# A change to a kernel

A Trainium2 kernel in raw Bass. Each change is traced through the code before it is run; then its result is given, and at the end why.

## The inputs

The reference program's inputs, by name, type and shape:

~~~text
x: float32 [32, 128, 256]
ctx_1024: float32 [32, 128, 256]
g_xattn: float32 [1]
g_ffn: float32 [1]
L0_xattn_Wi: float32 [256, 256]
L0_xattn_bi: float32 [256]
L0_xattn_Wg: float32 [256, 256]
L0_xattn_bg: float32 [256]
L0_xattn_A: float32 [256, 256]
L0_xattn_Bm: float32 [256, 256]
L0_xattn_Wo: float32 [256, 256]
L0_xattn_bo: float32 [256]
L0_xattn_decay: float32 [1, 16, 1]
L0_ffn_w_shared_in: float32 [256, 512]
L0_ffn_w_shared_out: float32 [256, 256]
L0_ffn_w1_shared: float32 [256, 512]
L0_ffn_w2: float32 [8, 256, 256]
L0_ffn_w_gate: float32 [256, 8]
L0_ffn_gate_bias: float32 [8]
~~~

## The kernel

This version passes the check below. Parts that the changes do not touch are left out, as marked.

~~~python
from contextlib import ExitStack
import concourse.bass as bass
from concourse import mybir
F32 = mybir.dt.float32
F32R = mybir.dt.float32r
F16 = mybir.dt.float16
U32 = mybir.dt.uint32
I32 = mybir.dt.int32
ALU = mybir.AluOpType
ACT = mybir.ActivationFunctionType
AX_X = mybir.AxisListType.X
P = 128
B, S, D = 32, 128, 256
KC = D // P
# ... lines 15 to 17 left out
STEPS = 8
HALVES = 2
J = STEPS // HALVES
TOK = STEPS * B
# ... lines 22 to 24 left out
PSCALE = 256.0
# ... lines 26 to 30 left out
def gated_layer(nc, x, ctx_in, g_xattn, g_ffn, Wi, bi, Wg, bg, A, Bm, Wo, bo, decay,
                w_shared_in, w_shared_out, w1_shared, w2, w_gate, gate_bias, out):
    with ExitStack() as stack:
        def sb(name, shape, dt=F32):
            return stack.enter_context(nc.sbuf_tensor(name, shape, dt))
# ... lines 36 to 39 left out
        def sem(name):
            return stack.enter_context(nc.semaphore(name))
        x_tiles = x.rearrange("b (u j s) d -> u b j (s d)", j=J, s=HALVES)
        c_tiles = ctx_in.rearrange("b (u t) (k i r) -> u i b (t k) r", t=STEPS, k=KC, i=BLOCKS)
        o_tiles = out.rearrange("b (u j s) d -> u b j (s d)", j=J, s=HALVES)
        raw_sq = {n: sb(f"raw_{n}", [P, KC, D]) for n in ("Wi", "Wg", "Bm", "A", "Wo", "so")}
        raw_wide = {n: sb(f"raw_{n}", [P, KC, 2 * D]) for n in ("sh", "w1")}
        raw_wgate = sb("raw_wgate", [P, KC, E])
        cols = sb("cols", [P, 4])
# ... lines 49 to 55 stand in the diff
        for n in ("sh", "w1"):
            split[n] = (sb(f"{n}_hi", [P, KC, 2 * D], F16), sb(f"{n}_lo", [P, KC, 2 * D], F16))
        split["w2"] = (sb("w2_hi", [P, KC, E, D], F16), sb("w2_lo", [P, KC, E, D], F16))
        wgate_s = sb("wgate_s", [P, KC, 2 * E], F16)
        raw_w2 = [sb(f"raw_w2_{e}", [P, KC, D]) for e in range(E)]
        squares = {n: sb(f"squares_{n}", [P, KC, 2 * D]) for n in ("sh", "w1")}
        ones = sb("ones", [P, P])
# ... lines 63 to 76 left out
        a16 = (sb("a16_hi", [P, KC, D], F16), sb("a16_lo", [P, KC, D], F16))
        bm_bias = sb("bm_bias", [P, KC, TOK])
# ... lines 79 to 85 left out
        bo_all = sb("bo_all", [P, D])
        bo_fold = sb("bo_fold", [P, D])
# ... lines 88 to 91 left out
        x_sb = two("x_sb", [P, HALVES * D])
        c_sb = two("c_sb", [P, STEPS * KC, 32])
        c_turned = sb("c_turned", [P, STEPS * KC, B])
        xr_sb = two("xr_sb", [P, HALVES * D])
        xn1 = one("xn1", [P, HALVES, D])
        c2 = one("c2", [P, KC, B, STEPS + 1])
        r = two("r", [P, KC, B, STEPS + 1])
        ret = one("ret", [P, KC, TOK])
        ret_s = [(sb("ret_hi", [P, KC, TOK], F32R), sb("ret_lo", [P, KC, TOK], F32R))] * 2
# ... lines 101 to 107 stand in the diff
        u_lo = two("u_lo", [P, KC, B], F16)
        u_full = two("u_full", [P, KC, B])
        x1 = two("x1", [P, HALVES, D])
        xn2 = one("xn2", [P, HALVES, D])
        xn2_s = [(sb("xn2_hi", [P, KC, TOK], F16), sb("xn2_lo", [P, KC, TOK], F16))] * 2
        sil_s = sb("sil_s", [P, KC, TOK])
        sil_w = sb("sil_w", [P, KC, TOK])
        hs = sb("hs", [P, KC, TOK])
        hid = sb("hid", [P, KC, TOK])
        hs_s = (sb("hs_hi", [P, KC, TOK], F16), sb("hs_lo", [P, KC, TOK], F16))
        hid_s = [(sb(f"hid_hi{n}", [P, KC, TOK], F16), sb(f"hid_lo{n}", [P, KC, TOK], F16)) for n in range(2)]
        acc = two("acc", [P, HALVES, D])
# ... lines 120 to 149 left out
        rec = [stack.enter_context(nc.psum_tensor(f"rec{n}", [P, KC, TOK], F32)) for n in range(2)]
        bank = [stack.enter_context(nc.psum_tensor(f"bank{n}", [P, 512], F32)) for n in range(6)]
# ... lines 152 to 159 left out
        setup_dve = sem("setup_dve")
        setup_act = sem("setup_act")
        wide_hi = sem("wide_hi")
        wide_lo = sem("wide_lo")
        ffn2_hi = sem("ffn2_hi")
        so_split = sem("so_split")
        w2_lo = sem("w2_lo")
        wmax_ready, wsum_done, scale_chain, squares_ready, bound_root, scaled = (
            sem(n) for n in ("wmax_ready", "wsum_done", "scale_chain", "squares_ready", "bound_root", "scaled"))
        ln1_stats, ln1_aggr, ln1_var, ln1_rstd, ln1_shift, xn1_ready = (sem(n) for n in ("ln1_stats", "ln1_aggr", "ln1_var", "ln1_rstd", "ln1_shift", "xn1_ready"))
# ... lines 170 to 176 stand in the diff
        uh_ready = [sem(f"uh_ready{t}") for t in range(STEPS)]
        uf_ready = sem("uf_ready")
        ul_ready = [sem(f"ul_ready{t}") for t in range(STEPS)]
        sum_done = [sem(f"sum_done{t}") for t in range(STEPS)]
        st_ready = [sem(f"st_ready{t}") for t in range(STEPS)]
        st_hi, st_lo = sem("st_hi_ready"), sem("st_lo_ready")
        wo_bias = sem("wo_bias")
# ... lines 184 to 210 left out
        def flat(t3):
            return t3.rearrange("p a b -> p (a b)")
        class Static:
            static = True
            def n(self, m):
                return m + 1
# ... lines 217 to 224 left out
            def has(self, m):
                return 0 <= m < TILES
# ... lines 227 to 236 left out
            def n(self, m):
                return self.kept(("n", m), self.reg * 2 + (m + 1))
# ... lines 239 to 246 left out
            def has(self, m):
                return True
# ... lines 249 to 261 left out
        first = Static()
# ... lines 263 to 324 left out
        def _(pe):
            def transposed(dst, src):
                for kr in range(KC):
                    for kc in range(KC):
                        last = pe.transpose(dst[:, kc * D + kr * P:kc * D + (kr + 1) * P],
                                            src[:, kr, kc * P:(kc + 1) * P], ident[:, :])
                return last
            def composed(dst, right):
                for kc in range(KC):
                    for mk in range(KC):
                        last = pe.matmul(dst[:, kc * D:(kc + 1) * D], raw_sq["Wi"][:, mk, kc * P:(kc + 1) * P],
                                         right[:, mk, :], start=(kc == 0 and mk == 0), stop=(mk == KC - 1),
                                         skip_group_check=True)
                return last
            def feature_product(dst, n, acts, start, col=0, done=None):
                w_hi, w_lo = split[n]
                a_hi, a_lo = acts
                first = start
                for oc in range(KC):
                    o = dst[:, oc * TOK:(oc + 1) * TOK]
                    at = slice(col + oc * P, col + (oc + 1) * P)
                    for kc in range(KC):
                        for w, a in ((w_hi, a_hi), (w_hi, a_lo), (w_lo, a_hi)):
                            last = pe.matmul(o, w[:, kc, at], a[:, kc, :], start=first,
                                             stop=(kc == KC - 1 and w is w_lo), skip_group_check=True)
                            first = False
                return last
            def token_product(dst, w, acts, s, start):
                a_hi, a_lo = acts
                first = start
                for kc in range(KC):
                    for a, part in ((a_hi, 0), (a_hi, 1), (a_lo, 0)):
                        last = pe.matmul(dst, a[:, kc, s * P:(s + 1) * P], w(part, kc), start=first,
                                         stop=(kc == KC - 1 and a is a_lo), skip_group_check=True)
                        first = False
                return last
            def recurrence(i, t, k):
                if not k.has(i):
                    return
                o = step_of(rec[i % 2], t)
                pe.wait_ge(uh_ready[t], k.n(i))
                for oc in range(KC):
                    for kc in range(KC):
                        for w in a16:
                            pe.matmul(o[:, oc, :], w[:, kc, oc * P:(oc + 1) * P], u_hi[t % 2][:, kc, :],
                                      start=False, stop=False, skip_group_check=True)
                pe.wait_ge(ul_ready[t], k.n(i))
                for oc in range(KC):
                    for kc in range(KC):
                        last = pe.matmul(o[:, oc, :], a16[0][:, kc, oc * P:(oc + 1) * P], u_lo[t % 2][:, kc, :],
                                         start=False, stop=(kc == KC - 1), skip_group_check=True)
                last.then_inc(sum_done[t], 1)
            def pair(n, m, k):
# ... lines 378 to 380 left out
                last = token_product(bank[B_PAIR[n]][:, :],
                                     lambda part, kc: split["w2"][part][:, kc, 2 * q:2 * q + 2, :].rearrange("p e c -> p (e c)"),
# ... lines 383 to 387 left out
            def x_transposed(a, k):
# ... lines 389 to 393 left out
                for s in range(HALVES):
                    for kc in range(KC):
                        last = pe.transpose(bank[B_TX][:, kc * TOK + s * P:kc * TOK + (s + 1) * P],
                                            xn1[a % 2][:, s, kc * P:(kc + 1) * P], ident[:, :])
                last.then_inc(tx_done, 1)
            def x1_transposed(c, k):
# ... lines 400 to 404 left out
                for s in range(HALVES):
                    for kc in range(KC):
                        last = pe.transpose(bank[B_T2][:, kc * TOK + s * P:kc * TOK + (s + 1) * P],
                                            xn2[c % 2][:, s, kc * P:(kc + 1) * P], ident[:, :])
                last.then_inc(t2_done, 1)
            def inp_product(a, k):
# ... lines 411 to 416 left out
                feature_product(bank[B_INP], "inp", ret_s[a % 2], True).then_inc(inp_done, 1)
            def gate_product(a, k):
# ... lines 419 to 422 left out
                feature_product(bank[B_GATE], "gate", ret_s[a % 2], True).then_inc(gate_done, 1)
            def addend_bm(a, k):
                if not k.has(a):
                    return
                pe.wait_ge(bias_in, k.n(a))
                rec_flat = flat(rec[a % 2][:, :, :])
                feature_product(rec_flat, "bm", ret_s[a % 2], False).then_inc(bm_done, 1)
# ... lines 430 to 438 stand in the diff
                pe.matmul(flat(rec[0][:, :, :])[:, at], ident[:, :], ident[:, :], start=(n == 0),
                          stop=(n == WARMUP - 1), skip_group_check=True)
            pe.wait_ge(load["Wi"], 16)
            transposed(bank[3], raw_sq["Wi"]).then_inc(setup_pe, 1)
            pe.wait_ge(load["Wg"], 16)
            transposed(bank[4], raw_sq["Wg"]).then_inc(setup_pe, 1)
            pe.wait_ge(load["Bm"], 16)
            transposed(bank[5], raw_sq["Bm"]).then_inc(setup_pe, 1)
            x_transposed(0, first)
            pe.wait_ge(setup_act, 3)
            composed(flat(rec[1][:, :, :]), WgT).then_inc(setup_pe, 1)
            pe.wait_ge(setup_dve, 2)
            inp_product(0, first)
            pe.wait_ge(load["biases"], BIASES)
            pe.wait_ge(setup_act, 4)
            for n, m in enumerate((WgT, BmT)):
                for oc in range(KC):
                    for mk in range(KC):
                        last = pe.matmul(bank[4][:, n * KC + oc:n * KC + oc + 1], m[:, mk, oc * P:(oc + 1) * P],
                                         cols[:, mk:mk + 1], start=(n == 0 and oc == 0 and mk == 0),
                                         stop=(mk == KC - 1), skip_group_check=True)
            last.then_inc(setup_pe, 1)
            pe.wait_ge(setup_dve, 3)
# ... lines 462 to 464 left out
            composed(flat(rec[1][:, :, :]), BmT).then_inc(setup_pe, 1)
            x_transposed(1, first)
            pe.wait_ge(load["Wo"], 16)
            pe.wait_ge(setup_dve, 6)
            for kr in range(KC):
                for kc in range(KC):
# ... lines 471 to 480 stand in the diff
            gate_product(1, first)
            recurrence(0, 2, first)
            recurrence(0, 3, first)
            addend_bm(1, first)
            recurrence(0, 4, first)
            x_transposed(2, first)
# ... lines 487 to 492 left out
            for n, at in (("sh", bank[0]), ("w1", bank[5])):
                for kc in range(KC):
                    last = pe.matmul(at[:, :], ones[:, :], squares[n][:, kc, :], start=(kc == 0), stop=(kc == KC - 1),
                                     skip_group_check=True)
# ... lines 497 to 500 left out
            def iteration(i, k):
                a, c, d, e = i + 1, i - 1, i - 2, i - 3
                ahead = k.static and i == 1
                recurrence(i, 0, k)
                if ahead:
# ... lines 506 to 518 left out
                if k.has(c):
# ... lines 520 to 522 left out
                    for s in range(HALVES):
                        last = token_product(bank[B_WO][:, s * D:(s + 1) * D],
                                             lambda part, kc: split["wo"][part][:, kc, :], st_s[c % 2], s, False)
# ... lines 526 to 533 left out
                if ahead:
                    addend_bm(a, k)
                if k.has(d):
# ... lines 537 to 540 left out
                    for s in range(HALVES):
                        last = token_product(bank[B_SO][:, s * D:(s + 1) * D],
                                             lambda part, kc: split["so"][part][:, kc, :], hs_s, s, s == 0)
# ... lines 544 to 551 left out
                if ahead:
# ... lines 553 to 559 left out
                if not ahead:
# ... lines 561 to 563 left out
                if ahead:
# ... lines 565 to 571 left out
                if not ahead:
                    x1_transposed(c, k)
                recurrence(i, 5, k)
                if ahead:
                    kept_warm(2)
                    x1_transposed(c, k)
                if k.has(d):
                    if k.has(a):
                        pe.wait_ge(inp_ready, k.n(a))
# ... lines 581 to 589 left out
                if ahead:
                    kept_warm(2)
                if k.has(c):
# ... lines 593 to 596 left out
                    feature_product(bank[B_SHA], "sh", xn2_s[c % 2], True)
                    if k.has(d):
                        pe.wait_ge(pair_used[1], k.n(d))
                    feature_product(bank[B_SHB], "sh", xn2_s[c % 2], True, col=D).then_inc(sh_done, 1)
                    if k.has(a):
                        pe.wait_ge(gt_ready, k.n(a))
                    elif k.has(e):
                        pe.wait_ge(pair_used[5], k.n(e))
                    for s in range(HALVES):
                        for kc in range(KC):
                            for v in xn2_s[c % 2]:
                                last = pe.matmul(bank[B_LG][:, s * 2 * E:(s + 1) * 2 * E], v[:, kc, s * P:(s + 1) * P],
                                                 wgate_s[:, kc, :], start=(s == 0 and kc == 0 and v is xn2_s[c % 2][0]),
                                                 stop=(kc == KC - 1 and v is xn2_s[c % 2][1]), skip_group_check=True)
                    last.then_inc(lg_done, 1)
                recurrence(i, 7, k)
                if not ahead:
                    addend_a(a, k)
                if k.has(c):
# ... lines 616 to 621 left out
                    feature_product(bank[B_W1A], "w1", xn2_s[c % 2], True)
                    if k.has(d):
                        pe.wait_ge(pair_used[4], k.n(d))
                    feature_product(bank[B_W1B], "w1", xn2_s[c % 2], True, col=D).then_inc(w1_done, 1)
            run(pe, iteration)
        @block.scalar
        def _(act):
            def tanh_step(i, t, k):
                if k.has(i):
# ... lines 631 to 633 left out
                    act.activation(step_of(state[i % 2], t), step_of(rec[i % 2], t), ACT.Tanh,
                                   scale=1.0 / PSCALE).then_inc(st_ready[t], 1)
            def context_squares(a, k):
# ... lines 637 to 639 left out
                if k.has(a - 1):
                    act.wait_ge(r_ready, k.n(a - 1))
                    act.copy(c2[a % 2][:, :, :, 0], r[(a - 1) % 2][:, :, :, STEPS])
                for kc in range(KC):
                    last = act.activation(c2[a % 2][:, kc, :, 1:STEPS + 1],
                                          c_turned[:, :, :].rearrange("p (t k) b -> p k b t", k=KC)[:, kc], ACT.Square)
                last.then_inc(c2_ready, 1)
            def bias_set(a, k):
                if not k.has(a):
                    return
# ... lines 650 to 656 stand in the diff
            def wo_preset(c, k):
# ... lines 658 to 664 stand in the diff
                         bo_fold[:, :].unsqueeze(1).to_broadcast([P, HALVES, D])).then_inc(wo_bias, 1)
            def ret_high(a, k):
                if not k.has(a):
                    return
                act.wait_ge(ret_ready, k.n(a))
                if k.has(a - 1):
                    act.wait_ge(bm_done, k.n(a - 1))
                act.copy(flat(ret_s[a % 2][0][:, :, :]), flat(ret[a % 2][:, :, :])).then_inc(ret_hi, 1)
            def inp_biased(a, k):
# ... lines 674 to 676 left out
                if k.has(a - 1):
                    act.wait_ge(cn_ready, k.n(a - 1))
                for kc in range(KC):
                    last = act.activation(inp[a % 2][:, kc, :], bank[B_INP][:, kc * TOK:(kc + 1) * TOK],
                                          ACT.Identity, bias=cols[:, kc:kc + 1])
                last.then_inc(inp_ready, 1)
            def gate_tanh(a, k):
                if not k.has(a):
                    return
                act.wait_ge(gate_done, k.n(a))
                if k.has(a - 2):
                    act.wait_ge(uh_ready[STEPS - 1], k.n(a - 2))
                for kc in range(KC):
# ... lines 690 to 702 stand in the diff
                act.wait_ge(ln1_shift, k.n(f))
                if k.has(f - 1):
                    act.wait_ge(tx_done, k.n(f - 1))
                for s in range(HALVES):
                    last = act.activation(xn1[f % 2][:, s, :], x_sb[f % 2][:, s * D:(s + 1) * D], ACT.Identity,
                                          bias=nr1[f % 2][:, s:s + 1], scale=rs1[f % 2][:, s:s + 1])
                last.then_inc(xn1_ready, 1)
# ... lines 710 to 719 left out
            def w2_high(e):
                act.wait_ge(load["w2"], 16 * E)
                act.wait_ge(scale_chain, 15)
                act.mul(raw_w2[e][:, :, :], raw_w2[e][:, :, :], scale[:, W2:W2 + 1]).then_inc(scaled, 1)
                act.wait_ge(scaled, e + 4)
                act.copy(split["w2"][0][:, :, e, :], raw_w2[e][:, :, :]).then_inc(ffn2_hi, 1)
            act.wait_ge(consts, 1)
            act.activation(tgf[:, :], minus_half[:, 0:1], ACT.Silu).then_inc(setup_act, 1)
# ... lines 728 to 730 left out
            act.copy(flat(split["inp"][0][:, :, :]), bank[3][:, :]).then_inc(setup_act, 1)
            act.wait_ge(setup_pe, 2)
            act.copy(flat(WgT[:, :, :]), bank[4][:, :]).then_inc(setup_act, 1)
            act.wait_ge(setup_pe, 3)
            act.mul(flat(BmT[:, :, :]), bank[5][:, :], PSCALE).then_inc(setup_act, 1)
            ret_high(0, first)
            act.wait_ge(setup_pe, 4)
            act.copy(flat(split["gate"][0][:, :, :]), flat(rec[1][:, :, :])).then_inc(setup_act, 1)
            x_normalised(1, first)
            act.wait_ge(load["biases"], BIASES)
            inp_biased(0, first)
            bias_set(0, first)
# ... lines 743 to 751 stand in the diff
            bias_set(1, first)
            ret_high(1, first)
            act.wait_ge(load["small"], SMALL)
            act.activation(tgx[:, :], gx[:, :], ACT.Tanh)
            act.wait_ge(setup_act, 1)
            act.activation(tgf[:, :], gf[:, :], ACT.Tanh).then_inc(setup_act, 1)
            tanh_step(0, 0, first)
            act.wait_ge(load["sh"], 16)
            act.activation(flat(squares["sh"][:, :, :]), flat(raw_wide["sh"][:, :, :]), ACT.Square).then_inc(squares_ready, 1)
            tanh_step(0, 1, first)
            inp_biased(1, first)
            act.wait_ge(load["w1"], 16)
            act.activation(flat(squares["w1"][:, :, :]), flat(raw_wide["w1"][:, :, :]), ACT.Square).then_inc(squares_ready, 1)
# ... lines 765 to 771 stand in the diff
            tanh_step(0, 5, first)
            act.wait_ge(scale_chain, 7)
            act.mul(flat(raw_wide["sh"][:, :, :]), flat(raw_wide["sh"][:, :, :]), scale[:, SH:SH + 1]).then_inc(scaled, 1)
            act.wait_ge(scaled, 1)
            act.copy(flat(split["sh"][0][:, :, :]), flat(raw_wide["sh"][:, :, :])).then_inc(wide_hi, 1)
            tanh_step(0, 6, first)
            ret_high(2, first)
            act.wait_ge(setup_pe, 8)
            act.wait_ge(setup_act, 9)
            act.mul(flat(split["wo"][0][:, :, :]), bank[4][:, :], fold[:, 0:1]).then_inc(setup_act, 1)
            tanh_step(0, 7, first)
            act.wait_ge(load["so"], 16)
            act.mul(flat(split["so"][0][:, :, :]), flat(raw_sq["so"][:, :, :]), fold[:, 1:2]).then_inc(ffn2_hi, 1)
            act.wait_ge(load["wgate"], 16)
            act.wait_ge(setup_dve, 1)
            act.mul(flat(raw_wgate[:, :, :]), flat(raw_wgate[:, :, :]), scale[:, WGATE:WGATE + 1]).then_inc(scaled, 1)
            act.mul(flat(raw_wide["w1"][:, :, :]), flat(raw_wide["w1"][:, :, :]), scale[:, W1:W1 + 1]).then_inc(scaled, 1)
            act.wait_ge(scaled, 2)
            act.copy(wgate_s[:, :, 0:E], raw_wgate[:, :, :]).then_inc(wide_hi, 1)
            act.wait_ge(scaled, 3)
            act.copy(flat(split["w1"][0][:, :, :]), flat(raw_wide["w1"][:, :, :])).then_inc(wide_hi, 1)
            def iteration(i, k):
                a, c, d, f = i + 1, i - 1, i - 2, i + 2
                ahead = k.static and i == 1
                if k.has(c):
# ... lines 797 to 799 left out
                    act.copy(flat(st_s[c % 2][0][:, :, :]), flat(state[c % 2][:, :, :])).then_inc(st_hi, 1)
                tanh_step(i, 0, k)
                if ahead:
                    inp_biased(a, k)
                if k.has(d):
# ... lines 805 to 811 left out
                    act.copy(flat(hs_s[0][:, :, :]), flat(hs[:, :, :])).then_inc(hs_hi, 1)
                wo_preset(c, k)
                tanh_step(i, 1, k)
                if ahead:
                    gate_tanh(a, k)
                context_squares(f, k)
                bias_set(a, k)
                if k.has(d):
                    act.wait_ge(hid_ready, k.n(d))
                    if k.has(d - 2):
                        act.wait_ge(pair_done[E - 1], k.n(d - 2))
                    act.copy(flat(hid_s[d % 2][0][:, :, :]), flat(hid[:, :, :])).then_inc(hid_hi, 1)
                if ahead:
# ... lines 825 to 832 stand in the diff
                    act.wait_ge(ld_ready, k.n(d))
                    if k.has(d - 1):
                        act.wait_ge(numden, k.n(d - 1))
                    act.activation(flat(lt[:, :, :]), flat(ld[:, :, :]), ACT.Tanh, scale=0.5).then_inc(lt_ready, 1)
                if ahead:
                    w2_high(2)
                tanh_step(i, 3, k)
                if not ahead:
                    x1_normalised(c, k)
                if ahead:
                    w2_high(3)
                tanh_step(i, 4, k)
                if ahead:
                    x1_normalised(c, k)
                if not ahead:
                    inp_biased(a, k)
                    gate_tanh(a, k)
                if ahead:
                    w2_high(4)
                tanh_step(i, 5, k)
                if k.has(c):
                    act.wait_ge(t2_done, k.n(c))
# ... lines 855 to 862 stand in the diff
                x_normalised(f, k)
                if ahead:
                    w2_high(6)
                tanh_step(i, 7, k)
                if k.has(c):
                    act.wait_ge(sh_done, k.n(c))
                    if k.has(c - 1):
                        act.wait_ge(hs_ready, k.n(c - 1))
                    act.activation(flat(sil_s[:, :, :]), bank[B_SHA][:, :], ACT.Silu, scale=in_un[:, 0:1]).then_inc(sil_s_ready, 1)
                if ahead:
# ... lines 873 to 875 left out
        def _(dve):
            def low(n, whole, hi, signal):
                dve.tensor_tensor(n, whole, hi.bitcast(F32), ALU.subtract).then_inc(signal, 1)
# ... lines 879 to 887 left out
            def power_scales(lo, hi, n):
# ... lines 889 to 895 left out
                dve.tensor_scalar(scale[:, cols], scale[:, cols], HEADROOM, None, ALU.mult).then_inc(scale_chain, 1)
                dve.wait_ge(scale_chain, n + 4)
                dve.reciprocal(unscale[:, cols], scale[:, cols]).then_inc(scale_chain, 1)
            def gated_state(i, t, k):
# ... lines 900 to 905 left out
                old, gate = step_of(state[i % 2], t), step_of(gt[m % 2], t_next)
                if t_next == 0:
                    dve.wait_ge(gt_ready, k.n(m))
                dve.wait_ge(st_ready[t], k.n(i))
                dve.scalar_tensor_tensor(out=u_hi[p][:, :, :], in0=gate, scalar=1.0, in1=old,
                                         op0=ALU.add, op1=ALU.mult).then_inc(uh_ready[t_next], 1)
                dve.scalar_tensor_tensor(out=u_full[p][:, :, :], in0=gate, scalar=1.0, in1=old,
                                         op0=ALU.add, op1=ALU.mult).then_inc(uf_ready, 1)
                dve.wait_ge(uf_ready, k.steps(m, t_next))
                dve.tensor_tensor(u_lo[p][:, :, :], u_full[p][:, :, :], u_hi[p][:, :, :],
                                  ALU.subtract).then_inc(ul_ready[t_next], 1)
            def add_pair(n, m, k):
# ... lines 918 to 925 left out
                dve.scalar_tensor_tensor(out=o, in0=bank[B_PAIR[n]][:, 0:D], scalar=wts[m % 2][:, s, 2 * q:2 * q + 1],
                                         in1=o, op0=ALU.mult, op1=ALU.add).then_inc(pair_half, 1)
                dve.wait_ge(pair_half, k.pairs(m, n))
                dve.scalar_tensor_tensor(out=o, in0=bank[B_PAIR[n]][:, D:2 * D], scalar=wts[m % 2][:, s, 2 * q + 1:2 * q + 2],
                                         in1=o, op0=ALU.mult, op1=ALU.add).then_inc(pair_used[n], 1)
# ... lines 931 to 937 left out
            def scanned(a, k):
# ... lines 939 to 941 left out
                dve.tensor_tensor_scan(r[a % 2][:, :, :, :].rearrange("p c b t -> p (c b t)"),
                                       dmask[:, :, :, :].rearrange("p c b t -> p (c b t)"),
                                       c2[a % 2][:, :, :, :].rearrange("p c b t -> p (c b t)"),
                                       0.0, ALU.mult, ALU.add).then_inc(r_ready, 1)
            def retained(a, k):
# ... lines 947 to 952 left out
                for kc in range(KC):
                    last = dve.tensor_tensor(halves(ret[a % 2][:, kc, :]), halves(bank[B_TX][:, kc * TOK:(kc + 1) * TOK]),
                                             by_time(r[a % 2][:, kc, :, 1:STEPS + 1]), ALU.mult)
                last.then_inc(ret_ready, 1)
            def ret_low(a, k):
# ... lines 958 to 960 left out
                dve.wait_ge(ret_ready, k.n(a))
                if k.has(a - 1):
                    dve.wait_ge(bm_done, k.n(a - 1))
                low(flat(ret_s[a % 2][1][:, :, :]), flat(ret[a % 2][:, :, :]), flat(ret_s[a % 2][0][:, :, :]), ret_lo)
            def blend(a, k):
                if not k.has(a):
                    return
# ... lines 968 to 983 stand in the diff
                dve.wait_ge(wo_done, k.n(c))
                dve.wait_ge(xr_in[c % 2], k.dma(c))
                dve.scalar_tensor_tensor(out=x1[c % 2][:, :, :].rearrange("p s d -> p (s d)"), in0=bank[B_WO][:, :],
                                         scalar=unscale[:, WO:WO + 1], in1=xr_sb[c % 2][:, :],
                                         op0=ALU.mult, op1=ALU.add).then_inc(x1_ready, 1)
            def x_stats(f, k):
                if not k.has(f):
                    return
                dve.wait_ge(x_in[f % 2], k.dma(f))
                for s in range(HALVES):
                    last = dve.bn_stats(st1[f % 2][:, s, :], x_sb[f % 2][:, s * D:(s + 1) * D])
# ... lines 995 to 1001 left out
            def x_variance(f, k):
# ... lines 1003 to 1006 left out
                dve.tensor_scalar(nm1[f % 2][:, :], mv1[f % 2][:, :, 0], -1.0, None, ALU.mult).then_inc(ln1_var, 1)
# ... lines 1008 to 1023 left out
            last.then_inc(setup_dve, 1)
            dve.wait_ge(setup_dve, 1)
            scanned(0, first)
            retained(0, first)
            dve.wait_ge(setup_act, 2)
            low(flat(split["inp"][1][:, :, :]), bank[3][:, :], flat(split["inp"][0][:, :, :]), setup_dve)
            ret_low(0, first)
            first_moments(1)
            dve.wait_ge(setup_act, 5)
            low(flat(split["gate"][1][:, :, :]), flat(rec[1][:, :, :]), flat(split["gate"][0][:, :, :]), setup_dve)
            dve.wait_ge(load["biases"], BIASES)
            dve.wait_ge(setup_pe, 5)
            dve.tensor_tensor(half_gate_bias[:, :], bank[4][:, 0:KC], cols[:, KC:2 * KC], ALU.add).then_inc(setup_dve, 1)
            dve.wait_ge(setup_dve, 4)
            dve.tensor_scalar(half_gate_bias[:, :], half_gate_bias[:, :], 0.5, None, ALU.mult).then_inc(setup_dve, 1)
# ... lines 1039 to 1049 stand in the diff
                                     in1=flat(a16[0][:, :, :]), op0=ALU.mult, op1=ALU.subtract).then_inc(setup_dve, 1)
            scanned(1, first)
            retained(1, first)
            ret_low(1, first)
            gated_state(0, 0, first)
            dve.wait_ge(setup_act, 9)
            for e in range(E):
                last = dve.memset(experts[:, e:e + 1], float(e))
            last.then_inc(setup_dve, 1)
            weight_max("Wo", WO, 16)
            weight_max("wgate", WGATE, 16)
            gated_state(0, 1, first)
            first_moments(2)
            weight_max("so", SO, 16)
            gated_state(0, 2, first)
            context_turned(2, first)
# ... lines 1066 to 1072 stand in the diff
            dve.wait_ge(wsum_done, 1)
            power_scales(WO, W2, 0)
            dve.wait_ge(scale_chain, 5)
            dve.tensor_scalar(in_un[:, :], unscale[:, SH:W2], 1.0 / XSCALE, None, ALU.mult).then_inc(scale_chain, 1)
            dve.tensor_tensor(fold[:, :], scale[:, WO:SH], tg[:, :], ALU.mult).then_inc(scale_chain, 1)
            dve.wait_ge(scale_chain, 7)
            dve.tensor_scalar(bo_fold[:, :], bo_all[:, :], fold[:, 0:1], None, ALU.mult)
# ... lines 1080 to 1085 left out
            dve.wait_ge(setup_act, 10)
            dve.scalar_tensor_tensor(out=flat(split["wo"][1][:, :, :]), in0=bank[4][:, :], scalar=fold[:, 0:1],
                                     in1=flat(split["wo"][0][:, :, :]),
                                     op0=ALU.mult, op1=ALU.subtract).then_inc(setup_dve, 1)
# ... lines 1090 to 1100 left out
            dve.tensor_tensor(bound[:, :], norms[:, :, 0], norms[:, :, 1], ALU.mult).then_inc(scale_chain, 1)
# ... lines 1102 to 1104 left out
            dve.scalar_tensor_tensor(out=flat(split["so"][1][:, :, :]), in0=flat(raw_sq["so"][:, :, :]), scalar=fold[:, 1:2],
                                     in1=flat(split["so"][0][:, :, :]),
                                     op0=ALU.mult, op1=ALU.subtract).then_inc(so_split, 1)
            def iteration(i, k):
                a, c, d, e, f = i + 1, i - 1, i - 2, i - 3, i + 2
                ahead = k.static and i == 1
# ... lines 1111 to 1113 left out
                if ahead:
# ... lines 1115 to 1119 left out
                    dve.tensor_scalar(hidden[:, :], hidden[:, :], HEADROOM / D, None, ALU.mult).then_inc(scale_chain, 1)
                    dve.wait_ge(scale_chain, 18)
                    dve.reciprocal(unhidden[:, :], hidden[:, :]).then_inc(scale_chain, 1)
                    dve.tensor_tensor(hid_in[:, :], in_un[:, 0:2], hidden[:, :], ALU.mult).then_inc(scale_chain, 1)
                    dve.wait_ge(scale_chain, 20)
                    dve.wait_ge(scale_chain, 16)
                    dve.tensor_tensor(out_un[:, 0:1], unhidden[:, 0:1], unscale[:, SO:SO + 1], ALU.mult)
                    dve.tensor_tensor(out_un[:, 1:2], unhidden[:, 1:2], unscale[:, W2:W2 + 1], ALU.mult).then_inc(scale_chain, 1)
                    dve.wait_ge(scale_chain, 21)
                    dve.tensor_tensor(tgf_un[:, :], out_un[:, 1:2], tgf, ALU.mult).then_inc(scale_chain, 1)
                    dve.wait_ge(scale_chain, 22)
                if k.has(d):
# ... lines 1132 to 1135 left out
                    dve.scalar_tensor_tensor(out=flat(hid[:, :, :]), in0=bank[B_W1B][:, :], scalar=hid_in[:, 1:2],
                                             in1=flat(sil_w[:, :, :]), op0=ALU.mult, op1=ALU.mult).then_inc(hid_ready, 1)
                context_turned(f, k)
                gated_state(i, 1, k)
                if ahead:
                    blend(a, k)
                if not ahead:
# ... lines 1143 to 1146 left out
                if k.has(d):
                    dve.wait_ge(top_ready, k.n(d))
                    dve.tensor_tensor(ld[:, :, :], top[:, :, :], top[:, :, 0:1].to_broadcast([P, HALVES, E]),
                                      ALU.subtract).then_inc(ld_ready, 1)
                    for n in range(HALVES):
                        last = dve.max_index(top_at[:, n, :], top[:, n, :], lg[:, n, :])
                    last.then_inc(top_at_ready, 1)
                add_pair(5, e, k)
                if k.has(d):
# ... lines 1156 to 1162 stand in the diff
                                                 chosen[:, n, :].unsqueeze(2).to_broadcast([P, 2, E]), ALU.is_equal)
                    last.then_inc(hot_ready, 1)
                if not early:
                    gated_state(i, 2, k)
                if not early:
                    projected(c, k)
                if not ahead:
# ... lines 1170 to 1178 left out
                if k.has(d):
                    dve.wait_ge(lt_ready, k.n(d))
                    dve.tensor_scalar(num[:, :, :], lt[:, :, :], 1.0, None, ALU.add)
                    dve.tensor_scalar(den[:, :, :], lt[:, :, :], -1.0, 1.0, ALU.mult, ALU.add).then_inc(numden, 1)
# ... lines 1183 to 1189 left out
                if k.has(c):
                    dve.wait_ge(ln2_aggr, k.n(c))
                    dve.tensor_scalar(ve2[c % 2][:, :], mv2[c % 2][:, :, 1], EPS, 1.0 / XSCALE ** 2, ALU.add, ALU.mult)
                    dve.tensor_scalar(nm2[c % 2][:, :], mv2[c % 2][:, :, 0], -1.0, None, ALU.mult).then_inc(ln2_var, 1)
# ... lines 1194 to 1196 left out
                if k.has(d):
# ... lines 1198 to 1200 left out
                    dve.scalar_tensor_tensor(out=acc[d % 2][:, :, :].rearrange("p s d -> p (s d)"), in0=bank[B_SO][:, :],
                                             scalar=out_un[:, 0:1], in1=x1[d % 2][:, :, :].rearrange("p s d -> p (s d)"),
                                             op0=ALU.mult, op1=ALU.add).then_inc(acc_ready, 1)
                    dve.wait_ge(rden_ready, k.n(d))
                    dve.tensor_tensor(ex[:, :, :], num[:, :, :], rden[:, :, :], ALU.mult).then_inc(ex_ready, 1)
                add_pair(7, e, k)
                if k.has(d):
# ... lines 1208 to 1210 left out
                    for n in range(HALVES):
                        last = dve.tensor_tensor(hot_w[:, n, :, :], hot[:, n, :, :],
                                                 ex[:, n, 0:2].unsqueeze(2).to_broadcast([P, 2, E]), ALU.mult)
# ... lines 1214 to 1219 left out
                    dve.tensor_scalar(rsg[:, :], rsum[:, :], tgf_un[:, 0:1], None, ALU.mult).then_inc(rsg_ready, 1)
                gated_state(i, 4, k)
                if k.has(d):
                    dve.wait_ge(rsg_ready, k.n(d))
                    dve.wait_ge(picked_ready, k.n(d))
                    dve.tensor_tensor(wts[d % 2][:, :, :], picked[:, :, :],
                                      rsg[:, :].unsqueeze(2).to_broadcast([P, HALVES, E]), ALU.mult).then_inc(wts_ready, 1)
# ... lines 1227 to 1233 left out
                if not ahead:
                    blend(a, k)
                x_aggregate(f, k)
                if k.has(c):
# ... lines 1238 to 1240 left out
                    dve.tensor_tensor(flat(xn2_s[c % 2][1][:, :, :]), bank[B_T2][:, :], flat(xn2_s[c % 2][0][:, :, :]),
                                      ALU.subtract).then_inc(xn2_lo, 1)
# ... lines 1243 to 1250 left out
                if k.has(c):
                    dve.wait_ge(lg_done, k.n(c))
                    product = bank[B_LG][:, 0:HALVES * 2 * E].rearrange("p (s v e) -> p s v e", s=HALVES, v=2)
                    dve.scalar_tensor_tensor(out=lg_b[:, :, :], in0=product[:, :, 0, :], scalar=in_un[:, 2:3],
                                             in1=gb_all[:, :].unsqueeze(1).to_broadcast([P, HALVES, E]),
                                             op0=ALU.mult, op1=ALU.add).then_inc(lg_b_ready, 1)
                    dve.wait_ge(lg_b_ready, k.n(c))
                    dve.scalar_tensor_tensor(out=lg[:, :, :], in0=product[:, :, 1, :], scalar=in_un[:, 2:3], in1=lg_b[:, :, :],
                                             op0=ALU.mult, op1=ALU.add).then_inc(lg_ready, 1)
                if k.has(c):
# ... lines 1261 to 1265 left out
                    dve.scalar_tensor_tensor(out=flat(hs[:, :, :]), in0=bank[B_SHB][:, :], scalar=hid_in[:, 0:1],
                                             in1=flat(sil_s[:, :, :]), op0=ALU.mult, op1=ALU.mult).then_inc(hs_ready, 1)
# ... lines 1268 to 1272 left out
        def _(pool):
# ... lines 1274 to 1278 left out
            def low(n, whole, hi, signal):
                pool.tensor_tensor(n, whole, hi, ALU.subtract).then_inc(signal, 1)
            def x_rstd(f, k):
# ... lines 1282 to 1286 left out
                pool.tensor_tensor(nr1[f % 2][:, :], nm1[f % 2][:, :], rs1[f % 2][:, :], ALU.mult).then_inc(ln1_shift, 1)
            def w2_low(e):
                pool.wait_ge(ffn2_hi, e + 2)
                low(split["w2"][1][:, :, e, :], raw_w2[e][:, :, :], split["w2"][0][:, :, e, :], w2_lo)
            with nc.allow_non_contiguous_dma(reason="small vectors"):
                for kc in range(KC):
                    pool.dma_start(dec_cols[:, kc:kc + 1],
                                 decay[0, kc * HEADS // KC:(kc + 1) * HEADS // KC, :].unsqueeze(1).to_broadcast([HEADS // KC, D // HEADS, 1])).then_inc(load["decay"], 16)
# ... lines 1295 to 1298 left out
            x_rstd(1, first)
            x_rstd(2, first)
            pool.wait_ge(wide_hi, 1)
            low(flat(split["sh"][1][:, :, :]), flat(raw_wide["sh"][:, :, :]), flat(split["sh"][0][:, :, :]), wide_lo)
            pool.wait_ge(scale_chain, 11)
            pool.tensor_tensor(bound[:, :], bound[:, :], minus_half[:, :], ALU.pow).then_inc(bound_root, 1)
            pool.wait_ge(wide_hi, 2)
# ... lines 1306 to 1318 stand in the diff
                if k.has(c):
                    pool.wait_ge(st_hi, k.n(c))
                    if k.has(c - 1):
                        pool.wait_ge(wo_done, k.n(c - 1))
                    low(flat(st_s[c % 2][1][:, :, :]), flat(state[c % 2][:, :, :]), flat(st_s[c % 2][0][:, :, :]), st_lo)
                if k.has(d):
                    pool.wait_ge(hs_hi, k.n(d))
                    if k.has(d - 1):
                        pool.wait_ge(so_done, k.n(d - 1))
                    low(flat(hs_s[1][:, :, :]), flat(hs[:, :, :]), flat(hs_s[0][:, :, :]), hs_lo)
                    pool.wait_ge(hid_hi, k.n(d))
                    if k.has(d - 2):
                        pool.wait_ge(pair_done[E - 1], k.n(d - 2))
# ... lines 1332 to 1339 stand in the diff
                    pool.tensor_tensor(nr2[c % 2][:, :], nm2[c % 2][:, :], rs2[c % 2][:, :], ALU.mult).then_inc(ln2_shift, 1)
                if ahead:
                    for expert in range(1, 5):
                        w2_low(expert)
# ... lines 1344 to 1351 stand in the diff
            run(pool, iteration)
_INS = ["x", "ctx_1024", "g_xattn", "g_ffn", "L0_xattn_Wi", "L0_xattn_bi", "L0_xattn_Wg", "L0_xattn_bg", "L0_xattn_A",
        "L0_xattn_Bm", "L0_xattn_Wo", "L0_xattn_bo", "L0_xattn_decay", "L0_ffn_w_shared_in", "L0_ffn_w_shared_out",
        "L0_ffn_w1_shared", "L0_ffn_w2", "L0_ffn_w_gate", "L0_ffn_gate_bias"]
_OUTS = [((B, S, D), "float32")]
def kernel(**inputs):
    import numpy as _np
# ... lines 1359 to 1373 left out
~~~

## The check

Each version is built for the chip and then run in the instruction-level simulator with its race detector on. The run must end, and the outputs must be finite and agree with the reference within bounds. A version can fail by a data race, a semaphore race, a deadlock, NaN or inf, wrong values, a read of memory that it has not written, or a refusal by the build. The simulator fills memory that was never written with NaN and refuses most reads of bytes that still belong to an earlier tile.

## Change 1, to the kernel above

~~~diff
--- before.py
+++ after.py
@@ -49,7 +49,8 @@
         WgT = sb("WgT", [P, KC, D])
         BmT = sb("BmT", [P, KC, D])
         split = {}
-        for n in ("inp", "gate", "bm", "a"):
+        whole_a = sb("whole_a", [P, KC, D])
+        for n in ("inp", "gate", "bm"):
             split[n] = (sb(f"{n}_hi", [P, KC, D], F32R), sb(f"{n}_lo", [P, KC, D], F32R))
         for n in ("wo", "so"):
             split[n] = (sb(f"{n}_hi", [P, KC, D], F16), sb(f"{n}_lo", [P, KC, D], F16))
@@ -101,7 +102,6 @@
         gt = two("gt", [P, KC, TOK])
         inp = one("inp_sb", [P, KC, TOK])
         cn = one("cn", [P, KC, TOK])
-        cn_s = [(sb("cn_hi", [P, KC, TOK], F32R), sb("cn_lo", [P, KC, TOK], F32R))] * 2
         state = two("state", [P, KC, TOK])
         st_s = [(sb("st_hi", [P, KC, TOK], F16), sb("st_lo", [P, KC, TOK], F16))] * 2
         u_hi = two("u_hi", [P, KC, B], F16)
@@ -170,7 +170,7 @@
         turned, tx_done = sem("turned"), sem("tx_done")
         c2_ready, r_ready, ret_ready, ret_hi, ret_lo = (sem(n) for n in ("c2_ready", "r_ready", "ret_ready", "ret_hi_ready", "ret_lo_ready"))
         inp_done, gate_done = sem("inp_done"), sem("gate_done")
-        gt_ready, inp_ready, cn_ready, cn_hi, cn_lo = (sem(n) for n in ("gt_ready", "inp_ready", "cn_ready", "cn_hi_ready", "cn_lo_ready"))
+        gt_ready, inp_ready, cn_ready = sem("gt_ready"), sem("inp_ready"), sem("cn_ready")
         bias_in = sem("bias_in")
         bm_done = sem("bm_done")
         ac_done = sem("ac_done")
@@ -430,9 +430,12 @@
             def addend_a(a, k):
                 if not k.has(a):
                     return
-                pe.wait_ge(cn_hi, k.n(a))
-                pe.wait_ge(cn_lo, k.n(a))
-                feature_product(flat(rec[a % 2][:, :, :]), "a", cn_s[a % 2], False).then_inc(ac_done, 1)
+                pe.wait_ge(cn_ready, k.n(a))
+                for oc in range(KC):
+                    for kc in range(KC):
+                        last = pe.matmul(rec[a % 2][:, oc, :], whole_a[:, kc, oc * P:(oc + 1) * P], cn[a % 2][:, kc, :],
+                                         start=False, stop=(kc == KC - 1), skip_group_check=True)
+                last.then_inc(ac_done, 1)
             pe.wait_ge(consts, 1)
             for n in range(WARMUP):
                 at = slice((n * P) % (KC * TOK), (n * P) % (KC * TOK) + P)
@@ -471,10 +474,11 @@
                     last = pe.matmul(bank[4][:, kc * D + kr * P:kc * D + (kr + 1) * P], raw_sq["Wo"][:, kr, kc * P:(kc + 1) * P],
                                      ident[:, :], start=(kr == 0 and kc == 0), stop=True, skip_group_check=True)
             last.then_inc(setup_pe, 1)
-            pe.wait_ge(setup_dve, 8)
+            pe.wait_ge(setup_act, 6)
+            pe.wait_ge(setup_dve, 7)
             addend_bm(0, first)
             addend_a(0, first)
-            pe.wait_ge(setup_dve, 9)
+            pe.wait_ge(setup_dve, 8)
             recurrence(0, 0, first)
             inp_product(1, first)
             recurrence(0, 1, first)
@@ -650,7 +654,7 @@
                 if k.static and a == 0:
                     act.wait_ge(setup_dve, 6)
                 if k.static and a == 1:
-                    act.wait_ge(setup_dve, 8)
+                    act.wait_ge(setup_dve, 7)
                 if k.has(a - 2):
                     act.wait_ge(st_ready[STEPS - 1], k.n(a - 2))
                 act.copy(flat(rec[a % 2][:, :, :]), flat(bm_bias[:, :, :])).then_inc(bias_in, 1)
@@ -658,7 +662,7 @@
                 if not k.has(c):
                     return
                 if k.static and c == 0:
-                    act.wait_ge(setup_dve, 11)
+                    act.wait_ge(setup_dve, 10)
                 if k.has(c - 1):
                     act.wait_ge(sil_w_ready, k.n(c - 1))
                 act.copy(bank[B_WO][:, :].rearrange("p (s d) -> p s d", s=HALVES),
@@ -690,13 +694,6 @@
                     last = act.activation(gt[a % 2][:, kc, :], bank[B_GATE][:, kc * TOK:(kc + 1) * TOK],
                                           ACT.Tanh, bias=half_gate_bias[:, kc:kc + 1], scale=0.5)
                 last.then_inc(gt_ready, 1)
-            def cn_high(a, k):
-                if not k.has(a):
-                    return
-                act.wait_ge(cn_ready, k.n(a))
-                if k.has(a - 1):
-                    act.wait_ge(ac_done, k.n(a - 1))
-                act.copy(flat(cn_s[a % 2][0][:, :, :]), flat(cn[a % 2][:, :, :])).then_inc(cn_hi, 1)
             def x_normalised(f, k):
                 if not k.has(f):
                     return
@@ -743,9 +740,8 @@
             act.wait_ge(setup_dve, 5)
             gate_tanh(0, first)
             act.wait_ge(setup_pe, 6)
-            act.mul(flat(split["a"][0][:, :, :]), bank[5][:, :], -0.5 * PSCALE).then_inc(setup_act, 1)
+            act.mul(flat(whole_a[:, :, :]), bank[5][:, :], -0.5 * PSCALE).then_inc(setup_act, 1)
             act.mul(flat(a16[0][:, :, :]), bank[5][:, :], 0.5 * PSCALE).then_inc(setup_act, 1)
-            cn_high(0, first)
             act.wait_ge(setup_pe, 7)
             act.copy(flat(split["bm"][0][:, :, :]), flat(rec[1][:, :, :])).then_inc(setup_act, 1)
             context_squares(1, first)
@@ -765,7 +761,6 @@
             tanh_step(0, 2, first)
             gate_tanh(1, first)
             tanh_step(0, 3, first)
-            cn_high(1, first)
             x_normalised(2, first)
             tanh_step(0, 4, first)
             context_squares(2, first)
@@ -825,8 +820,6 @@
                     w2_high(0)
                     w2_high(1)
                 tanh_step(i, 2, k)
-                if ahead:
-                    cn_high(a, k)
                 if not ahead:
                     ret_high(a, k)
                 if k.has(d):
@@ -855,8 +848,6 @@
                     if k.has(c - 1):
                         act.wait_ge(w1_done, k.n(c - 1))
                     act.copy(flat(xn2_s[c % 2][0][:, :, :]), bank[B_T2][:, :]).then_inc(xn2_hi, 1)
-                if not ahead:
-                    cn_high(a, k)
                 if ahead:
                     w2_high(5)
                 tanh_step(i, 6, k)
@@ -968,16 +959,9 @@
                 dve.wait_ge(inp_ready, k.n(a))
                 dve.wait_ge(gt_ready, k.n(a))
                 if k.has(a - 1):
-                    dve.wait_ge(cn_hi, k.n(a - 1))
-                    dve.wait_ge(cn_lo, k.n(a - 1))
+                    dve.wait_ge(ac_done, k.n(a - 1))
                 dve.scalar_tensor_tensor(out=flat(cn[a % 2][:, :, :]), in0=flat(gt[a % 2][:, :, :]), scalar=-1.0,
                                          in1=flat(inp[a % 2][:, :, :]), op0=ALU.add, op1=ALU.mult).then_inc(cn_ready, 1)
-            def cn_low(a):
-                dve.wait_ge(cn_hi, first.n(a))
-                if a > 0:
-                    dve.wait_ge(ac_done, first.n(a - 1))
-                dve.wait_ge(cn_ready, first.n(a))
-                low(flat(cn_s[a % 2][1][:, :, :]), flat(cn[a % 2][:, :, :]), flat(cn_s[a % 2][0][:, :, :]), cn_lo)
             def projected(c, k):
                 if not k.has(c):
                     return
@@ -1039,11 +1023,6 @@
             dve.tensor_copy(bm_bias[:, :, :], bank[4][:, KC:2 * KC].unsqueeze(2).to_broadcast([P, KC, TOK])).then_inc(setup_dve, 1)
             context_turned(1, first)
             blend(0, first)
-            dve.wait_ge(setup_act, 7)
-            dve.scalar_tensor_tensor(out=flat(split["a"][1][:, :, :]), in0=bank[5][:, :], scalar=-0.5 * PSCALE,
-                                     in1=flat(split["a"][0][:, :, :]).bitcast(F32),
-                                     op0=ALU.mult, op1=ALU.subtract).then_inc(setup_dve, 1)
-            cn_low(0)
             dve.wait_ge(setup_act, 8)
             low(flat(split["bm"][1][:, :, :]), flat(rec[1][:, :, :]), flat(split["bm"][0][:, :, :]), setup_dve)
             dve.scalar_tensor_tensor(out=flat(a16[1][:, :, :]), in0=bank[5][:, :], scalar=0.5 * PSCALE,
@@ -1066,7 +1045,6 @@
             blend(1, first)
             weight_max("sh", SH, 16)
             gated_state(0, 3, first)
-            cn_low(1)
             weight_max("w1", W1, 16)
             gated_state(0, 4, first)
             scanned(2, first)
@@ -1156,7 +1134,7 @@
                     dve.wait_ge(top_at_ready, k.n(d))
                     dve.tensor_copy(chosen[:, :, :], top_at[:, :, 0:2]).then_inc(chosen_ready, 1)
                     if k.static and d == 0:
-                        dve.wait_ge(setup_dve, 10)
+                        dve.wait_ge(setup_dve, 9)
                     dve.wait_ge(chosen_ready, k.n(d))
                     for n in range(HALVES):
                         last = dve.tensor_tensor(hot[:, n, :, :], experts[:, :].unsqueeze(1).to_broadcast([P, 2, E]),
@@ -1306,13 +1284,6 @@
             low(wgate_s[:, :, E:2 * E], raw_wgate[:, :, :], wgate_s[:, :, 0:E], wide_lo)
             pool.wait_ge(wide_hi, 3)
             low(flat(split["w1"][1][:, :, :]), flat(raw_wide["w1"][:, :, :]), flat(split["w1"][0][:, :, :]), wide_lo)
-            def cn_low(a, k):
-                if not k.has(a):
-                    return
-                pool.wait_ge(cn_hi, k.n(a))
-                if k.has(a - 1):
-                    pool.wait_ge(ac_done, k.n(a - 1))
-                low(flat(cn_s[a % 2][1][:, :, :]), flat(cn[a % 2][:, :, :]), flat(cn_s[a % 2][0][:, :, :]).bitcast(F32), cn_lo)
             def iteration(i, k):
                 a, c, d, f = i + 1, i - 1, i - 2, i + 2
                 ahead = k.static and i == 1
@@ -1332,8 +1303,6 @@
                     low(flat(hid_s[d % 2][1][:, :, :]), flat(hid[:, :, :]), flat(hid_s[d % 2][0][:, :, :]), hid_lo)
                 if ahead:
                     w2_low(0)
-                    cn_low(a, k)
-                if k.has(c):
                     pool.wait_ge(ln2_var, k.n(c))
                     pool.tensor_tensor(rs2[c % 2][:, :], ve2[c % 2][:, :], minus_half[:, :], ALU.pow).then_inc(ln2_rstd, 1)
                     pool.wait_ge(ln2_rstd, k.n(c))
@@ -1344,8 +1313,6 @@
                 if k.static and i == 2:
                     for expert in range(6, E):
                         w2_low(expert)
-                if not ahead:
-                    cn_low(a, k)
                 x_rstd(f, k)
                 if ahead:
                     w2_low(5)
~~~

### Trace

1. The diff in order.
 - `whole_a` is a new F32 SBUF tile [P, KC, D]. `split["a"]` (two F32R tiles) goes, and so does `cn_s` (two F32R tiles).
 - Semaphores `cn_hi` and `cn_lo` go.
 - `addend_a` becomes four matmuls from `whole_a` and `cn` into `rec[a % 2]`, behind `cn_ready`.
 - PE set-up waits change: `setup_dve` 8 becomes `setup_act` 6 plus `setup_dve` 7, and 9 becomes 8.
 - `bias_set` goes from 8 to 7, and `wo_preset` from 11 to 10.
 - ACT `cn_high` and its four calls go. The multiply from `bank[5]` now writes `whole_a`.
 - `blend` waits `ac_done` instead of `cn_hi` and `cn_lo`. DVE `cn_low`, its two calls and the `split["a"][1]` subtraction go.
 - The `experts` wait goes from 10 to 9.
 - Pool `cn_low` and two calls go, and with the first call the line `if k.has(c):`.

2. Space: removed are two tiles of 2 KiB (`a`) and two of KC*TOK*4 = 2 KiB (`cn_s`) per partition; added is one of 2 KiB. The total shrinks.

3. Who writes `whole_a` before PE reads it? `act.mul(flat(whole_a[:, :, :]), bank[5][:, :], -0.5 * PSCALE).then_inc(setup_act, 1)`. The printed increments of `setup_act` run: Silu 1, `inp` 2, `WgT` 3, `BmT` 4, `gate` 5, `whole_a` 6, `a16[0]` 7, `bm` 8. This agrees with DVE's waits for 2 (`inp`), 5 (`gate`) and 8 (`bm`). `pe.wait_ge(setup_act, 6)` therefore covers exactly this write, ahead of `addend_a(0, first)`.

4. Is the new matmul legal? Stationary `whole_a[:, kc, ...]` is [128, 128] F32, moving `cn[...][:, kc, :]` is [128, 256] F32, and output `rec[a % 2][:, oc, :]` is 256 fp32 = 1 KiB, inside one bank. Both operands have one dtype, and the set-up `composed` matmuls already take fp32 operands. `start=False` adds to what `bias_set` and `addend_bm` left in `rec`, as the old product did. For TOK = 256, `rec[:, oc, :]` is the same range as the old `dst[:, oc * TOK:(oc + 1) * TOK]`. The sum over kc is the whole-precision form of the three-term product, so the values are not worse.

5. The `setup_dve` renumbering. The old order was 1 (line 1023), 2 `inp`, 3 `gate`, 4 and 5 `half_gate_bias`, 6 `bm_bias`, 7 `a` low, 8 `bm` low, 9 `a16[1]`, 10 `experts`, 11 `wo` low. With one removed: `bm` low 7, `a16[1]` 8, `experts` 9, `wo` 10. `addend_bm(0)` waits 7, `recurrence(0, 0)` waits 8, `bias_set(1)` waits 7 (the read of `rec[1]` by `bm` low is over), and the `hot` code waits 9. `wo_preset` waits 10, which also comes after `bo_fold` in the DVE stream. Each constant lands on its producer.

6. Do two engines meet on `bank[5]` now? ACT reads it for `whole_a` and `a16[0]` (6 and 7). DVE reads it only after `dve.wait_ge(setup_act, 8)`. The removed wait for 7 was weaker than the remaining one, so nothing is lost.

7. Can `blend` overwrite `cn`, a single buffer, while PE reads it? It now waits `ac_done` at n(a - 1), and the PE matmuls increment that on their last instruction; matmuls complete in program order, as the Trainium skill's tensor engine page states. For a = 1 the wait is 1, given by `addend_a(0, first)`, which PE issues before `recurrence(0, 0)` and which needs `cn_ready` 1 from `blend(0)`, earlier on DVE. In steady trips `blend(i + 1)` needs `addend_a(i)`, issued in trip i - 1. No cycle appears there. `inp_biased` still waits `cn_ready` before it overwrites `inp`.

8. The Pool hunk, read as it stands afterwards:
 `if ahead:` / `w2_low(0)` / `pool.wait_ge(ln2_var, k.n(c))` / `pool.tensor_tensor(rs2[c % 2]..., ALU.pow).then_inc(ln2_rstd, 1)` / `pool.wait_ge(ln2_rstd, k.n(c))` / `pool.tensor_tensor(nr2[c % 2]...).then_inc(ln2_shift, 1)`.
 Before, the last four stood under `if k.has(c):`. Is the new condition equivalent? `ahead = k.static and i == 1`, while `has(c)` is `0 <= c < TILES` for static trips and `True` for loop trips.

9. By trip. At i = 1, c = 0: `ahead` is true, and Pool raises `ln2_rstd` and `ln2_shift` to 1. At i = 2, c = 1: `ahead` is false, nothing is issued. In a loop trip `k.static` is false, so nothing is issued. In the last static trips i is not 1, again nothing. So `ln2_rstd` and `ln2_shift` stop at 1, and `rs2`, `nr2` are written once only, for slot c % 2 = 0.

10. Does anything else on Pool supply them? The other printed Pool producers are `x_rstd`, which writes `rs1` and `nr1` for the first norm, and the low halves. None names `ln2_shift`.

11. Who needs them? DVE still produces `ve2` and `nm2` for every c under `if k.has(c):`, with `ln2_var`. ACT calls `x1_normalised(c, k)` in every trip; its body is in left-out lines, so its wait is not visible. Its printed sibling `x_normalised` opens with `act.wait_ge(ln1_shift, k.n(f))`, and `ln2_shift` exists for the same hand-over from Pool. A passing kernel under a race detector must order ACT's read of `rs2`/`nr2` after Pool's write for each c, so the wait has to be for n(c).

12. Consequence at i = 2: `x1_normalised(1, k)` needs `ln2_shift` at 2, and the value stays at 1. ACT's stream is in order, so `tanh_step(2, 4)` and all after it are not issued. DVE's `gated_state(2, 4)` waits `st_ready[4]`, and PE's `recurrence(2, 5)` waits `uh_ready[5]`. PE's `x1_transposed(1)` gets no input either. All engines stop, on every schedule.

13. Could another fault come first? Trip 1 keeps its full normalisation, and steps 3 to 7 found the orders that they traced intact. If the hidden wait were missing, slot 1 of `rs2`/`nr2` would be read unwritten, a less likely path. The forecast is that the run stops in trip 2, with ACT waiting on the second-norm shift that Pool no longer makes.

Verdict before the run: it deadlocks (chance of passing: 2 in 100).

### Result

The version deadlocked.

~~~text
DeadlockException: Deadlock detected!
simulate(): machine quiescent with 42 timeline(s) still parked — deadlock:
  core 0 I-3092: parked on SemWait { wait: SyncWait { sync_type: semaphore, id: 199, ant_name: Some("ln2_shift"), wait_mode: sem_ge_imm, wait_value: Some(2), wait_reg: None }, receive_overhead_ns: 4 }
  core 0 I-3867: parked on SemWait { wait: SyncWait { sync_type: semaphore, id: 186, ant_name: Some("st_ready4"), wait_mode: sem_ge_imm, wait_value: Some(3), wait_reg: None }, receive_overhead_ns: 7 }
  core 0 I-5166: parked on SemWait { wait: SyncWait { sync_type: semaphore, id: 138, ant_name: Some("ln1_var"), wait_mode: sem_ge_imm, wait_value: Some(5), wait_reg: None }, receive_overhead_ns: 35 }
  core 0 I-5279: parked on SemWait { wait: SyncWait { sync_type: semaphore, id: 141, ant_name: Some("xn1_ready"), wait_mode: sem_ge_reg, wait_value: None, wait_reg: Some("SP_tmp_122") }, receive_overhead_ns: 0 }
  core 0 I-921: parked on SemWait { wait: SyncWait { sync_type: semaphore, id: 200, ant_name: Some("xn2_ready"), wait_mode: sem_ge_imm, wait_value: Some(2), wait_reg: None }, receive_overhead_ns: 29 }
[cut]
~~~

## Trying a fix

Steps 8 to 12 found this fault. I-3092 is parked on `ln2_shift` at 2, n(1), and I-3867 on `st_ready4` at 3, n(2). I-921 waits for `xn2_ready` at 2. The list is cut. Pool needs its `if k.has(c):` back, separate from `ahead`.

~~~diff
--- before.py
+++ after.py
@@ -1304,4 +1304,5 @@
                 if ahead:
                     w2_low(0)
+                if k.has(c):
                     pool.wait_ge(ln2_var, k.n(c))
                     pool.tensor_tensor(rs2[c % 2][:, :], ve2[c % 2][:, :], minus_half[:, :], ALU.pow).then_inc(ln2_rstd, 1)
~~~

Pool again makes `rs2` and `nr2` for every c and raises `ln2_shift` to n(c), so trip 2 gets its 2. The patch adds no tile or semaphore, and `cn_low` stays gone. The remaining risk is a fault after trip 2 that the stop hid, such as a race on the single `cn`; `blend` waits for `ac_done` at n(a - 1), which covers the read by PE. A left-out wait with an old `setup_dve` number is less likely. Chance of passing: 93 in 100.

The patched version passed the check.

The pass confirms that Pool's second-norm lines belong under `if k.has(c):`; no further fault showed in the check, and the patched version was not run on a chip. The patch cures the fault with the guard that stood there before, adds no wait and gives up no part of the change: `whole_a`, the single `cn` product and the renumbered waits all stay. The printed lines show no other place to mend.

## Why change 1 failed

The deciding rule is in the code: a wait for n(c) needs an increment for each c, so the producer must run for every c for which its consumer waits. Before the change `if k.has(c):` gave that, and `if ahead:` held only `w2_low(0)` and `cn_low(a, k)`. A chip would likely hang too: the Trainium skill's hang page lists unsatisfiable semaphore waits as a cause of hangs. Not run there.

The trace in hindsight. Step 9 decided it, by running the new condition through trips 1, 2 and the loop; step 12 carried it to the stop.

Step 12 is wrong on PE: "PE's `recurrence(2, 5)` waits `uh_ready[5]`". In trip 2 `x1_transposed(c, k)` stands before `recurrence(i, 5, k)`, so PE stops there, likely the parked `xn2_ready` 2, and never reaches that recurrence.

Step 10's list of Pool's other producers is incomplete: it leaves out the printed `bound` line, which signals `bound_root`, and the `dec_cols` loads. Neither names `ln2_shift`, so its conclusion stands.

Step 11 rested on the left-out body of `x1_normalised`; the message settles that a wait for `ln2_shift` 2 exists. Step 5 gives line 1023 for the first `setup_dve` increment; by the printed numbering, lines up to 1023 are left out and it is line 1024. The recounts in steps 2, 3 and 5 hold. The patched version keeps the `whole_a` and renumbering edits, and its pass supports steps 3 to 7.

To carry over. When a block is deleted just ahead of another guarded block, check whether that block's own `if` went with it, and run the new guard through each trip against every wait that counts its increments.
